# Harmonic layer: reordering the Scalar engine's per-chunk work so that the harmonics are copied to PSUM one chunk ahead

A Trainium2 kernel in raw Bass, reviewed for correctness before it was run.

## The reference

~~~python
import numpy as np
import jax
import jax.numpy as jnp
def _softmax(x, axis=-1):
    return jax.nn.softmax(x, axis=axis)
def _gelu(x):
    return jax.nn.gelu(x, approximate=True)
def _silu(x):
    return jax.nn.silu(x)
def _sigmoid(x):
    return jax.nn.sigmoid(x)
def _layernorm(x, axis=-1, eps=1e-05):
    m = jnp.mean(x, axis=axis, keepdims=True)
    v = jnp.var(x, axis=axis, keepdims=True)
    return (x - m) / jnp.sqrt(v + eps)
def _scatter_add(tgt, idx, src, axis=0):
    return tgt.at[idx].add(src)
def _segment_sum(src, seg, n):
    return jax.ops.segment_sum(src, seg, n)
kernel_name = 'mk_gnn_preln_d4_gnn_r16_fb955f'
def setup_inputs(seed: int=0):
    np.random.seed(seed)
    _w = jnp.asarray
    def _rec_inputs():
        import jax
        import jax.numpy as jnp
        _gk = jax.random.key(seed)
        x = -0.0009044 + 1 * jax.random.normal(jax.random.fold_in(_gk, 1), (6250, 32), jnp.float32)
        src = jax.random.randint(jax.random.fold_in(_gk, 2), (200000,), 0, 6250, jnp.int32)
        dst = jnp.minimum((6250 * jax.random.uniform(jax.random.fold_in(_gk, 3), (200000,)) ** 2.0).astype(jnp.int32), 99999)
        _o = jnp.argsort(dst, stable=True)
        src = src[_o]
        dst = dst[_o]
        edge_attr_3 = -0.000451519 + 1.00018 * jax.random.normal(jax.random.fold_in(_gk, 12), (200000, 3), jnp.float32)
        edge_attr_32 = -9.77346e-05 + 0.999888 * jax.random.normal(jax.random.fold_in(_gk, 13), (200000, 32), jnp.float32)
        return (x, src, dst, edge_attr_3, edge_attr_32)
    x, src, dst, edge_attr_3, edge_attr_32 = _rec_inputs()
    def _L0_gnn_setup():
        import jax, jax.numpy as jnp
        import numpy as np
        def real_sh_l3(vec):
            r = jnp.sqrt(jnp.sum(vec * vec, axis=-1, keepdims=True))
            v = vec / jnp.maximum(r, jnp.asarray(1e-12, vec.dtype))
            x, y, z = (v[:, 0], v[:, 1], v[:, 2])
            x2, y2, z2 = (x * x, y * y, z * z)
            C0 = 0.28209479177387814
            C1 = 0.4886025119029199
            Y = [jnp.full_like(x, C0), C1 * y, C1 * z, C1 * x, 1.0925484305920792 * x * y, 1.0925484305920792 * y * z, 0.31539156525252005 * (3.0 * z2 - 1.0), 1.0925484305920792 * x * z, 0.5462742152960396 * (x2 - y2), 0.5900435899266435 * y * (3.0 * x2 - y2), 2.890611442640554 * x * y * z, 0.4570457994644658 * y * (5.0 * z2 - 1.0), 0.3731763325901154 * z * (5.0 * z2 - 3.0), 0.4570457994644658 * x * (5.0 * z2 - 1.0), 1.445305721320277 * z * (x2 - y2), 0.5900435899266435 * x * (x2 - 3.0 * y2)]
            return jnp.stack(Y, axis=-1)
        key = jax.random.key(seed)
        k1, k2, k3, k4, k5 = jax.random.split(key, 5)
        n_atoms, hidden, num_irreps, out_ch = (3125, 32, 16, 32)
        n_edges = 50000
        node_features = jax.random.normal(k1, (n_atoms, hidden), dtype=jnp.float32)
        edge_vectors = jax.random.normal(k2, (n_edges, 3), dtype=jnp.float32)
        edge_index = jax.random.randint(k3, (2, n_edges), 0, n_atoms, dtype=jnp.int64)
        fan_in = hidden * num_irreps
        W = jax.random.normal(k4, (fan_in, out_ch), dtype=jnp.float32) / np.sqrt(fan_in)
        b = jax.random.normal(k5, (out_ch,), dtype=jnp.float32) * 0.01
        return {'node_features': node_features, 'edge_vectors': edge_vectors, 'edge_index': edge_index, 'W': W, 'b': b}
    _L0_gnn_all = _L0_gnn_setup()
    _L0_gnn_in = {k: v for k, v in _L0_gnn_all.items() if k in ('W', 'b')}
    del _L0_gnn_all
    def _L1_gnn_setup():
        import jax, jax.numpy as jnp
        import numpy as np
        N_NODES = 3125
        DEG = 16
        N_HEAD = 4
        F_IN = 32
        F_OUT = 32
        key = jax.random.key(seed)
        k_h, k_w, k_fw, k_fb = jax.random.split(key, 4)
        h = jax.random.normal(k_h, (N_NODES, F_IN), dtype=jnp.float32)
        src = jnp.repeat(jnp.arange(N_NODES, dtype=jnp.int64), DEG)
        offs = (jnp.arange(DEG, dtype=jnp.int64) + 1) * 97
        dst = (src.reshape(N_NODES, DEG) + offs[None, :]).reshape(-1) % N_NODES
        edge_index = jnp.stack([src, dst], axis=0)
        gain = 1.414
        bound_w = gain * np.sqrt(6.0 / (F_IN + F_OUT))
        w = jax.random.uniform(k_w, (N_HEAD, F_IN, F_OUT), jnp.float32, -bound_w, bound_w)
        bound_fc = np.sqrt(1.0 / (2 * F_OUT))
        fc_w = jax.random.uniform(k_fw, (1, 2 * F_OUT), jnp.float32, -bound_fc, bound_fc)
        fc_b = jax.random.uniform(k_fb, (1,), jnp.float32, -bound_fc, bound_fc)
        bias = jnp.zeros((F_OUT,), jnp.float32)
        return {'h': h, 'edge_index': edge_index, 'w': w, 'fc_w': fc_w, 'fc_b': fc_b, 'bias': bias}
    _L1_gnn_all = _L1_gnn_setup()
    _L1_gnn_in = {k: v for k, v in _L1_gnn_all.items() if k in ('w', 'fc_w', 'fc_b', 'bias')}
    del _L1_gnn_all
    def _L2_gnn_setup():
        import jax, jax.numpy as jnp
        import numpy as np
        EPS_DENOM = 1e-07
        EPS_NORM = 1e-05
        def _fcnn(x, W1, b1, W2, b2):
            return jax.nn.relu(x @ W1 + b1) @ W2 + b2
        key = jax.random.key(seed)
        N, E, D, H = (6250, 100000, 32, 128)
        ks = jax.random.split(key, 11)
        node_features = jax.random.normal(ks[0], (N, D), jnp.float32)
        edge_features = jax.random.normal(ks[1], (E, D), jnp.float32)
        edge_index = jax.random.randint(ks[2], (2, E), 0, N, dtype=jnp.int64)
        sD = 1.0 / np.sqrt(D)
        sH = 1.0 / np.sqrt(H)
        W1a = jax.random.normal(ks[3], (D, H), jnp.float32) * sD
        b1a = jax.random.normal(ks[4], (H,), jnp.float32) * sD
        W2a = jax.random.normal(ks[5], (H, D), jnp.float32) * sH
        b2a = jax.random.normal(ks[6], (D,), jnp.float32) * sH
        W1b = jax.random.normal(ks[7], (D, H), jnp.float32) * sD
        b1b = jax.random.normal(ks[8], (H,), jnp.float32) * sD
        W2b = jax.random.normal(ks[9], (H, D), jnp.float32) * sH
        b2b = jax.random.normal(ks[10], (D,), jnp.float32) * sH
        return dict(node_features=node_features, edge_features=edge_features, W1a=W1a, b1a=b1a, W2a=W2a, b2a=b2a, W1b=W1b, b1b=b1b, W2b=W2b, b2b=b2b, edge_index=edge_index)
    _L2_gnn_all = _L2_gnn_setup()
    _L2_gnn_in = {k: v for k, v in _L2_gnn_all.items() if k in ('W1a', 'b1a', 'W2a', 'b2a', 'W1b', 'b1b', 'W2b', 'b2b')}
    del _L2_gnn_all
    def _L3_gnn_setup():
        import jax, jax.numpy as jnp
        import numpy as np
        N_NODES = 6250
        N_EDGES = 25000
        D = 32
        EH = 128
        STEPS = 6
        def _gru_cell(x, h, wih, whh, bih, bhh):
            gi = x @ wih.T + bih
            gh = h @ whh.T + bhh
            ir, iz, inn = jnp.split(gi, 3, axis=-1)
            hr, hz, hn = jnp.split(gh, 3, axis=-1)
            r = jax.nn.sigmoid(ir + hr)
            z = jax.nn.sigmoid(iz + hz)
            n = jnp.tanh(inn + r * hn)
            return (1.0 - z) * n + z * h
        key = jax.random.key(seed)
        ks = jax.random.split(key, 12)
        s = 0.05
        return {'n_feat': jax.random.normal(ks[0], (N_NODES, D), jnp.float32), 'e_feat': jax.random.normal(ks[1], (N_EDGES, D), jnp.float32), 'src': jax.random.randint(ks[2], (N_EDGES,), 0, N_NODES, jnp.int32), 'dst': jax.random.randint(ks[3], (N_EDGES,), 0, N_NODES, jnp.int32), 'lin0_w': jax.random.normal(ks[4], (D, D), jnp.float32) * s, 'lin0_b': jnp.zeros((D,), jnp.float32), 'en1_w': jax.random.normal(ks[5], (EH, D), jnp.float32) * s, 'en1_b': jnp.zeros((EH,), jnp.float32), 'en2_w': jax.random.normal(ks[6], (D * D, EH), jnp.float32) * s, 'en2_b': jnp.zeros((D * D,), jnp.float32), 'conv_bias': jnp.zeros((D,), jnp.float32), 'gru_wih': jax.random.normal(ks[7], (3 * D, D), jnp.float32) * s, 'gru_whh': jax.random.normal(ks[8], (3 * D, D), jnp.float32) * s, 'gru_bih': jnp.zeros((3 * D,), jnp.float32), 'gru_bhh': jnp.zeros((3 * D,), jnp.float32)}
    _L3_gnn_all = _L3_gnn_setup()
    _L3_gnn_in = {k: v for k, v in _L3_gnn_all.items() if k in ('lin0_w', 'lin0_b', 'en1_w', 'en1_b', 'en2_w', 'en2_b', 'conv_bias', 'gru_wih', 'gru_whh', 'gru_bih', 'gru_bhh')}
    del _L3_gnn_all
    return {'x': x, 'src': src, 'dst': dst, 'edge_attr_3': edge_attr_3, 'edge_attr_32': edge_attr_32, 'L0_gnn_W': _L0_gnn_in['W'], 'L0_gnn_b': _L0_gnn_in['b'], 'L1_gnn_w': _L1_gnn_in['w'], 'L1_gnn_fc_w': _L1_gnn_in['fc_w'], 'L1_gnn_fc_b': _L1_gnn_in['fc_b'], 'L1_gnn_bias': _L1_gnn_in['bias'], 'L2_gnn_W1a': _L2_gnn_in['W1a'], 'L2_gnn_b1a': _L2_gnn_in['b1a'], 'L2_gnn_W2a': _L2_gnn_in['W2a'], 'L2_gnn_b2a': _L2_gnn_in['b2a'], 'L2_gnn_W1b': _L2_gnn_in['W1b'], 'L2_gnn_b1b': _L2_gnn_in['b1b'], 'L2_gnn_W2b': _L2_gnn_in['W2b'], 'L2_gnn_b2b': _L2_gnn_in['b2b'], 'L3_gnn_lin0_w': _L3_gnn_in['lin0_w'], 'L3_gnn_lin0_b': _L3_gnn_in['lin0_b'], 'L3_gnn_en1_w': _L3_gnn_in['en1_w'], 'L3_gnn_en1_b': _L3_gnn_in['en1_b'], 'L3_gnn_en2_w': _L3_gnn_in['en2_w'], 'L3_gnn_en2_b': _L3_gnn_in['en2_b'], 'L3_gnn_conv_bias': _L3_gnn_in['conv_bias'], 'L3_gnn_gru_wih': _L3_gnn_in['gru_wih'], 'L3_gnn_gru_whh': _L3_gnn_in['gru_whh'], 'L3_gnn_gru_bih': _L3_gnn_in['gru_bih'], 'L3_gnn_gru_bhh': _L3_gnn_in['gru_bhh']}
def reference(x, src, dst, edge_attr_3, edge_attr_32, L0_gnn_W, L0_gnn_b, L1_gnn_w, L1_gnn_fc_w, L1_gnn_fc_b, L1_gnn_bias, L2_gnn_W1a, L2_gnn_b1a, L2_gnn_W2a, L2_gnn_b2a, L2_gnn_W1b, L2_gnn_b1b, L2_gnn_W2b, L2_gnn_b2b, L3_gnn_lin0_w, L3_gnn_lin0_b, L3_gnn_en1_w, L3_gnn_en1_b, L3_gnn_en2_w, L3_gnn_en2_b, L3_gnn_conv_bias, L3_gnn_gru_wih, L3_gnn_gru_whh, L3_gnn_gru_bih, L3_gnn_gru_bhh):
    import jax
    import jax.numpy as jnp
    def _L0_gnn_ref(node_features, edge_vectors, edge_index, W, b):
        import jax, jax.numpy as jnp
        import numpy as np
        def real_sh_l3(vec):
            r = jnp.sqrt(jnp.sum(vec * vec, axis=-1, keepdims=True))
            v = vec / jnp.maximum(r, jnp.asarray(1e-12, vec.dtype))
            x, y, z = (v[:, 0], v[:, 1], v[:, 2])
            x2, y2, z2 = (x * x, y * y, z * z)
            C0 = 0.28209479177387814
            C1 = 0.4886025119029199
            Y = [jnp.full_like(x, C0), C1 * y, C1 * z, C1 * x, 1.0925484305920792 * x * y, 1.0925484305920792 * y * z, 0.31539156525252005 * (3.0 * z2 - 1.0), 1.0925484305920792 * x * z, 0.5462742152960396 * (x2 - y2), 0.5900435899266435 * y * (3.0 * x2 - y2), 2.890611442640554 * x * y * z, 0.4570457994644658 * y * (5.0 * z2 - 1.0), 0.3731763325901154 * z * (5.0 * z2 - 3.0), 0.4570457994644658 * x * (5.0 * z2 - 1.0), 1.445305721320277 * z * (x2 - y2), 0.5900435899266435 * x * (x2 - 3.0 * y2)]
            return jnp.stack(Y, axis=-1)
        n_atoms = node_features.shape[0]
        sources, targets = (edge_index[0], edge_index[1])
        Y = real_sh_l3(edge_vectors)
        msg = node_features[sources][:, :, None] * Y[:, None, :]
        agg = jax.ops.segment_sum(msg, targets, num_segments=n_atoms)
        out = agg.reshape(n_atoms, -1) @ W + b
        return out
    def _L1_gnn_ref(h, edge_index, w, fc_w, fc_b, bias):
        import jax, jax.numpy as jnp
        import numpy as np
        N_NODES = 3125
        DEG = 16
        N_HEAD = 4
        F_IN = 32
        F_OUT = 32
        n_head, f_in, f_out = w.shape
        n = h.shape[0]
        src, dst = (edge_index[0], edge_index[1])
        hp = jnp.einsum('nf,hfo->hno', h, w)
        w_src = fc_w[0, :f_out]
        w_dst = fc_w[0, f_out:]
        a_src = jnp.einsum('hnf,f->hn', hp, w_src)
        a_dst = jnp.einsum('hnf,f->hn', hp, w_dst)
        e = a_src[:, src] + a_dst[:, dst] + fc_b[0]
        e = jax.nn.leaky_relu(e, negative_slope=0.2)
        seg_max = jax.ops.segment_max(e.T, src, num_segments=n)
        e = jnp.exp(e - seg_max.T[:, src])
        seg_sum = jax.ops.segment_sum(e.T, src, num_segments=n)
        att = e / seg_sum.T[:, src]
        msg = att[:, :, None] * hp[:, dst, :]
        agg = jax.vmap(lambda m: jax.ops.segment_sum(m, src, num_segments=n))(msg)
        out = agg.mean(axis=0) + bias
        return out
    def _L2_gnn_ref(node_features, edge_features, W1a, b1a, W2a, b2a, W1b, b1b, W2b, b2b, edge_index):
        import jax, jax.numpy as jnp
        import numpy as np
        EPS_DENOM = 1e-07
        EPS_NORM = 1e-05
        def _fcnn(x, W1, b1, W2, b2):
            return jax.nn.relu(x @ W1 + b1) @ W2 + b2
        x = node_features
        N = x.shape[0]
        h1 = _fcnn(x, W1a, b1a, W2a, b2a)
        h2 = _fcnn(x, W1b, b1b, W2b, b2b)
        s = jax.nn.sigmoid(edge_features)
        seg = jnp.concatenate([edge_index[0], edge_index[1]])
        nbr = jnp.concatenate([edge_index[1], edge_index[0]])
        s2 = jnp.concatenate([s, s], axis=0)
        denom = EPS_DENOM + jax.ops.segment_sum(s2, seg, num_segments=N)
        msg = s2 / denom[seg] * h2[nbr]
        agg = jax.ops.segment_sum(msg, seg, num_segments=N)
        h = h1 + agg
        mu = jnp.mean(h, axis=-1, keepdims=True)
        var = jnp.var(h, axis=-1, keepdims=True)
        hn = (h - mu) * jax.lax.rsqrt(var + EPS_NORM)
        return x + jax.nn.relu(hn)
    def _L3_gnn_ref(n_feat, e_feat, src, dst, lin0_w, lin0_b, en1_w, en1_b, en2_w, en2_b, conv_bias, gru_wih, gru_whh, gru_bih, gru_bhh):
        import jax, jax.numpy as jnp
        import numpy as np
        N_NODES = 6250
        N_EDGES = 25000
        D = 32
        EH = 128
        STEPS = 6
        def _gru_cell(x, h, wih, whh, bih, bhh):
            gi = x @ wih.T + bih
            gh = h @ whh.T + bhh
            ir, iz, inn = jnp.split(gi, 3, axis=-1)
            hr, hz, hn = jnp.split(gh, 3, axis=-1)
            r = jax.nn.sigmoid(ir + hr)
            z = jax.nn.sigmoid(iz + hz)
            n = jnp.tanh(inn + r * hn)
            return (1.0 - z) * n + z * h
        n_nodes = n_feat.shape[0]
        out = jax.nn.relu(n_feat @ lin0_w.T + lin0_b)
        h = out
        eh = jax.nn.relu(e_feat @ en1_w.T + en1_b)
        w_e = (eh @ en2_w.T + en2_b).reshape(-1, D, D)
        for _ in range(STEPS):
            msg = jnp.einsum('ei,eio->eo', out[src], w_e)
            agg = jax.ops.segment_sum(msg, dst, num_segments=n_nodes) + conv_bias
            m = jax.nn.relu(agg)
            h = _gru_cell(m, h, gru_wih, gru_whh, gru_bih, gru_bhh)
            out = h
        return out
    edge_index = jnp.stack([src, dst])
    h = jnp.maximum(_layernorm(x, axis=-1), 0.0)
    x = x + _L0_gnn_ref(h, edge_attr_3, edge_index, L0_gnn_W, L0_gnn_b)
    h = jnp.maximum(_layernorm(x, axis=-1), 0.0)
    x = x + _L1_gnn_ref(h, edge_index, L1_gnn_w, L1_gnn_fc_w, L1_gnn_fc_b, L1_gnn_bias)
    h = jnp.maximum(_layernorm(x, axis=-1), 0.0)
    x = x + _L2_gnn_ref(h, edge_attr_32, L2_gnn_W1a, L2_gnn_b1a, L2_gnn_W2a, L2_gnn_b2a, L2_gnn_W1b, L2_gnn_b1b, L2_gnn_W2b, L2_gnn_b2b, edge_index)
    h = jnp.maximum(_layernorm(x, axis=-1), 0.0)
    x = x + _L3_gnn_ref(h, edge_attr_32, src, dst, L3_gnn_lin0_w, L3_gnn_lin0_b, L3_gnn_en1_w, L3_gnn_en1_b, L3_gnn_en2_w, L3_gnn_en2_b, L3_gnn_conv_bias, L3_gnn_gru_wih, L3_gnn_gru_whh, L3_gnn_gru_bih, L3_gnn_gru_bhh)
    return x
_drawn_inputs = setup_inputs
def setup_inputs(seed=0):
    import zlib
    import numpy as np
    out = dict(_drawn_inputs(seed))
    spreads = {'L1_gnn_bias': (0.0, 0.1),
     'L3_gnn_lin0_b': (0.0, 0.1),
     'L3_gnn_en1_b': (0.0, 0.1),
     'L3_gnn_en2_b': (0.0, 0.1),
     'L3_gnn_conv_bias': (0.0, 0.1),
     'L3_gnn_gru_bih': (0.0, 0.1),
     'L3_gnn_gru_bhh': (0.0, 0.1)}
    factors = {'L0_gnn_b': 8.0, 'L1_gnn_fc_w': 3.331}
    for name, (base, spread) in spreads.items():
        noise = np.random.default_rng([zlib.crc32(name.encode()), seed]).standard_normal(out[name].shape)
        drawn = base * np.exp(spread * noise) if base else spread * noise
        out[name] = jnp.asarray(drawn.astype(out[name].dtype))
    for name, factor in factors.items():
        out[name] = (out[name] * factor).astype(out[name].dtype)
    return out
~~~

## The kernel before

This version passed the check below.

Parts that the change does not touch are left out, as marked.

~~~python
import concourse.bass as bass
from concourse import mybir
from contextlib import ExitStack
F32 = mybir.dt.float32
I32 = mybir.dt.int32
I16 = mybir.dt.int16
ALU = mybir.AluOpType
ACT = mybir.ActivationFunctionType
AXX = mybir.AxisListType.X
P = 128
D = 32
ROW = 40
W_SRC, W_DST, W_SLO, W_DLO, W_A3, W_A32 = 0, 1, 2, 3, 4, 7
NY = 16
HEADS = 4
EH = 128
STEPS = 6
U = 4
Q = 4
JOIN = 4
SUB = 32
NEAR = 4
EROW = 136
E_ONE, E_SRC, E_DST, E_TO = EH, EH + 1, EH + 2, EH + 6
TAIL = EROW - EH
RING = 8
# ... lines 27 to 39 left out
def shapes(n_nodes, n_edges):
# ... lines 41 to 64 left out
    return k
def each_turn(engine, first, end, turn, join=JOIN):
    whole = (end - first) // join
    if whole:
# ... lines 69 to 73 left out
def semaphores(k, ctx, prefix=""):
    def make(name):
        handle = ctx.enter_context(k.nc.semaphore(prefix + name))
# ... lines 77 to 79 left out
def rows_of(ap, p=P):
    return ap.rearrange("(b p) f -> p b f", p=p)
def spread(vector, parts=P):
    return vector.rearrange("(a f) -> a f", a=1).to_broadcast([parts, vector.shape[0]])
def column(vector):
# ... lines 85 to 106 left out
def load_and_prepare(k, a):
    nc = k.nc
    with ExitStack() as ctx:
        sb = lambda n, s, d=F32: ctx.enter_context(nc.sbuf_tensor(n, s, d))
# ... lines 111 to 123 left out
        tp = ctx.enter_context(nc.psum_tensor("prep_tp", [P, 4, 512], F32))
# ... lines 125 to 220 left out
def place_tiles(k, sb, nc, ctx, s):
# ... lines 222 to 231 left out
    mask = sb("mask", [P, T1]) if s else ctx.enter_context(nc.psum_tensor(f"mask{s}", [P, 2048], F32))
    sums = ctx.enter_context(nc.psum_tensor(f"count_sums{s}", [P, 512], F32))
# ... lines 234 to 292 left out
def place_edges(k, a):
    nc, s = k.nc, 1
    T1 = k.TC + 1
    with ExitStack() as ctx:
        sb = lambda n, sh, d=F32: ctx.enter_context(nc.sbuf_tensor(f"p1_{n}", sh, d))
# ... lines 298 to 331 left out
def refine_tiles(k, ctx):
    nc = k.nc
    f = Kit()
    NT, NB, NW = k.NT, k.NB, k.NW
# ... lines 336 to 342 left out
    sb = lambda n, sh, d=F32: ctx.enter_context(nc.sbuf_tensor(f"f_{n}", sh, d))
# ... lines 344 to 364 left out
    f.ps = ctx.enter_context(nc.psum_tensor("f_ps", [P, 4096], F32))
# ... lines 366 to 439 left out
def refine_rank(k, dve, f):
# ... lines 441 to 468 left out
    def mark(n, after):
        if after:
            dve.wait_ge(f.counted if n < KINDS else f.placed, after)
        v.tensor_scalar(mask[n % KINDS % 2], f.kind, float(n % KINDS), None, ALU.is_equal).then_inc(f.masked, 1)
    for n in range(KINDS):
# ... lines 474 to 557 left out
def sort_edges(k, a, s):
    nc = k.nc
    C = 11
    turns = k.TC // (2 * C)
    assert turns * 2 * C == k.TC
    with ExitStack() as ctx:
        sb = lambda n, sh, d=F32: ctx.enter_context(nc.sbuf_tensor(f"s{s}_{n}", sh, d))
# ... lines 565 to 573 left out
        EACH = C * 16
# ... lines 575 to 603 left out
        def _(pe):
            if s:
                count_up(k, pe, count, sums, counted, summed)
            else:
                refine_sum(k, pe, f)
        @block.vector
        def _(dve):
# ... lines 611 to 613 left out
            if s:
                place_key(k, dve, Steps(dve, steps), 0, tiles, counted, summed, numbered, table)
            else:
                refine_rank(k, dve, f)
        @block.gpsimd
        def _(pool):
# ... lines 620 to 624 left out
            if s:
                number_tiles(k, pool, tile_no, numbered)
            else:
                refine_number(k, f)
            pool.wait_ge(k.padded, 2 * Q * Q * 16)
# ... lines 630 to 641 left out
        def _(act):
            a_ = nc.scalar
            def pack(h, at, n, parts=P):
                a_.activation(rows[h][0:parts, 0:n, 0:4], k.words[0:parts, at, :], ACT.Copy)
                a_.activation(rows[h][0:parts, 0:n, W_A3:W_A3 + 3], attr3[0:parts, at, :], ACT.Copy)
                a_.activation(to[h][0:parts, 0:n], k.place[s][0:parts, at], ACT.Copy).then_inc(packed, 1)
            def turn(i, opening=False):
                for h in range(2):
                    if not opening:
                        act.wait_ge(sent[h], EACH * i + base[h])
                        act.sem_inc(free, 1)
# ... lines 653 to 662 left out
def read_sorted(k):
    nc = k.nc
    C = k.NT // Q // Q
    with ExitStack() as ctx:
        sb = lambda n, s, d=F32: ctx.enter_context(nc.sbuf_tensor(n, s, d))
# ... lines 668 to 672 left out
        t = sb("harm_t", [P, C, 6])
        harm = [sb(f"harm{h}", [P, C, NY]) for h in range(2)]
        rows_in = [sem(f"sorted_in{h}") for h in range(2)]
        squared, rooted = sem("vec_squared"), sem("vec_rooted")
# ... lines 677 to 679 left out
        K = 8
# ... lines 681 to 689 left out
        def _(act):
            with act.Fori(0, n // 2) as i:
                for h in range(2):
                    act.wait_ge(squared, 2 * i + h + 1)
                    nc.scalar.activation(t[:, :, 0], t[:, :, 0], ACT.Sqrt).then_inc(rooted, 1)
                    act.wait_ge(made, 2 * i + h + 1)
                    act.dma_start(k.harm_dram.rearrange("p (t j) -> p t j", j=NY)[:, bass.ds((2 * i + h) * C, C), :],
                                  harm[h][:, :, :]).then_inc(stored, 16)
                    act.wait_ge(stored, (2 * i + h + 3) * 16)
        @block.vector
        def _(dve):
# ... lines 701 to 705 left out
            with dve.Fori(0, n // 2) as i:
                for h in range(2):
# ... lines 708 to 737 left out
                    dve.wait_ge(stored, 16 * c + 16)
                    o = lambda j: harm[h][:, :, j]
                    v.memset(o(0), 0.28209479177387814)
                    for j, w in ((1, y), (2, z), (3, x)):
# ... lines 742 to 757 left out
def project_nodes(k, name, src, rhs, width, sinks, sink, finish=None, store=None):
    nc, G = k.nc, k.G
    with ExitStack() as ctx:
        sb = lambda n, s, d=F32: ctx.enter_context(nc.sbuf_tensor(f"{name}_{n}", s, d))
        pb = lambda n, s: ctx.enter_context(nc.psum_tensor(f"{name}_{n}", s, F32))
# ... lines 763 to 765 left out
        copied, turned, flattened = sem("copied"), sem("turned"), sem("flattened")
        multiplied, sunk, steps, stored = sem("multiplied"), sem("sunk"), sem("steps"), sem("stored")
        block = ctx.enter_context(nc.Block())
        @block.gpsimd
# ... lines 770 to 774 left out
        def _(pe):
            pe.sem_inc(turned, 1)
            with pe.Fori(0, k.NG) as g:
# ... lines 778 to 783 left out
                for j in range(G):
                    last = nc.tensor.matmul(product[:, j * width:(j + 1) * width], flat[:, j * P:(j + 1) * P],
                                            rhs, start=True, stop=True)
                last.then_inc(multiplied, 1)
        @block.scalar
        def _(act):
            act.sem_inc(multiplied, 1)
            with act.Fori(0, k.NG) as g:
                act.wait_ge(turned, g + 2)
                act.wait_ge(multiplied, g + 1)
                nc.scalar.activation(flat[:, :], turned_ps[:, 0:G * P], ACT.Copy).then_inc(flattened, 1)
        @block.vector
        def _(dve):
# ... lines 797 to 799 left out
            with dve.Fori(0, k.NG) as g:
                dve.wait_ge(multiplied, g + 2)
                turn = step.turn(g, sinks)
                sink(nc.vector, turn, bass.ds(g * G, G), taken)
# ... lines 804 to 816 left out
def harmonic_table(k):
    nc, G = k.nc, k.G
    with ExitStack() as ctx:
        sb = lambda n, s, d=F32: ctx.enter_context(nc.sbuf_tensor(n, s, d))
        sem = semaphores(k, ctx)
        group, flat, wide = sb("t0_group", [P, G, D]), sb("t0_flat", [D, G * P]), sb("t0_wide", [P, 2, G, NY * D])
        turned_ps = ctx.enter_context(nc.psum_tensor("t0_turned", [D, 1024], F32))
        product = ctx.enter_context(nc.psum_tensor("t0_product", [P, 6, 512], F32))
        copied, turned, flattened = sem("t0_copied"), sem("t0_turned_s"), sem("t0_flattened")
        multiplied, taken, stored = sem("t0_multiplied"), sem("t0_taken"), sem("t0_stored")
        out = rows_of(k.harm_table)
        block = ctx.enter_context(nc.Block())
# ... lines 829 to 834 left out
        def _(pe):
            pe.sem_inc(turned, 1)
            pe.sem_inc(taken, 6)
            with pe.Fori(0, k.NG) as g:
# ... lines 839 to 843 left out
                for j in range(G):
                    pe.wait_ge(taken, g * G + j + (6 if j == 0 else 1))
                    nc.tensor.matmul(product[:, j % 6, :], flat[:, j * P:(j + 1) * P], k.w0[:, :],
                                     start=True, stop=True).then_inc(multiplied, 1)
        @block.scalar
        def _(act):
            with act.Fori(0, k.NG) as g:
                act.wait_ge(turned, g + 2)
                act.wait_ge(taken, g * G + 6)
                nc.scalar.activation(flat[:, :], turned_ps[:, 0:G * P], ACT.Copy).then_inc(flattened, 1)
        @block.vector
        def _(dve):
            dve.sem_inc(stored, 16)
            for g in range(k.NG):
                if g >= 1:
                    dve.wait_ge(stored, g * 16)
                for j in range(G):
                    dve.wait_ge(multiplied, g * G + j + 1)
                    nc.vector.tensor_copy(wide[:, g % 2, j, :], product[:, j % 6, :]).then_inc(taken, 1)
        @block.sync
# ... lines 864 to 868 left out
def gather_all(k, pool, s, free, copied, passed, started, index, table, into, landed, base, before=0, written=None):
    g = k.nc.gpsimd
    fills = before // (k.TURNS * Q) * (2 * k.TURNS + 1)
    def fill(h, t):
        pool.sem_inc(passed, 1)
        g.tensor_copy(index[h][:, :], k.other[s][:, bass.ds(t, 2 * U)]).then_inc(copied, 1)
    def turn(i, opening=False):
        for q in range(Q):
            pool.wait_ge(free, i * Q + (q + before + 1))
# ... lines 878 to 886 left out
            if q == 0:
                if base or not opening:
                    for other in (2, 3):
                        pool.wait_ge(landed[other], i * (16 * U) + base)
# ... lines 891 to 899 left out
    turn(0, opening=True)
    each_turn(pool, 1, k.TURNS, turn)
    pool.wait_ge(copied, fills + (2 * k.TURNS + 1))
def one_hot_away(k, s, c, hot, near):
# ... lines 904 to 908 left out
def blocks_of(k, engine, s, c):
    _, at = k.nc.values_load_multi_w_load_instructions(
        k.tile_block[0:1, s, bass.ds(c * U + U, U)], engines=(engine.engine,), min_val=0, max_val=k.NB - 1,
        skip_runtime_bounds_check_because="the block of a tile is its node's number divided by 128, and NB blocks hold all nodes")
    return at
def harmonic_layer(k):
    nc, s = k.nc, 1
    with ExitStack() as ctx:
        sb = lambda n, sh, d=F32: ctx.enter_context(nc.sbuf_tensor(n, sh, d))
        pb = lambda n, sh: ctx.enter_context(nc.psum_tensor(n, sh, F32))
        sem = semaphores(k, ctx)
        index = [sb(f"h_index{h}", [P, 2 * U], I32) for h in range(2)]
        got = [sb(f"h_got{q}", [P, U, NY * D]) for q in range(Q)]
        harm = [sb(f"h_harm{q}", [P, U, NY]) for q in range(Q)]
        attr = [sb(f"h_attr{q}", [P, U, D]) for q in range(Q)]
        hot = [sb(f"h_hot{q}", [P, U, P]) for q in range(Q)]
        msg = [sb(f"h_msg{q}", [P, U, D]) for q in range(Q)]
        hidden = [sb(f"h_hidden{q}", [P, U * EH]) for q in range(Q)]
        turned = [sb(f"h_turned{q}", [D + 1, U * P]) for q in range(2)]
        product = [sb(f"h_product{h}", [P, U, NY * D]) for h in range(2)]
        big, small = sb("ln_big1", [P, k.NB, D]), sb("ln_small1", [P, 2, k.NB])
        sums = pb("h_sums", [P, 2048])
        turned_ps = pb("h_turned_ps", [D, U * P])
        harm_ps = [pb(f"h_harm_ps{h}", [P, 512]) for h in range(2)]
        hidden_ps = pb("h_hidden_ps", [P, U * P])
        free, copied, passed, started = (sem(f"h_{n}") for n in ("free", "copied", "passed", "started"))
        landed, base = k.landed, k.landed_base
        loaded = [sem(f"h_loaded{q}") for q in range(Q)]
        stored = [sem(f"h_stored{q}") for q in range(Q)]
        near, made, flipped, flat = sem("h_near"), sem("h_made"), sem("h_flipped"), sem("h_flat")
        hidden_done, hidden_made, multiplied, msg_made = sem("h_hid_done"), sem("h_hid_made"), sem("h_multiplied"), sem("h_msg_made")
        spread, ones_set = sem("h_spread"), sem("h_ones_set")
        steps, squares_summed, scaled = sem("h_steps"), sem("squares_summed1"), sem("scaled1")
        rows = k.edges[s].rearrange("(p t) w -> p t w", p=P)
        block = ctx.enter_context(nc.Block())
        @block.sync
        def _(sp):
            def turn(i):
                for q in range(Q):
                    c = i * Q + q
                    sp.wait_ge(free, c + 1)
                    sp.dma_start(harm[q][:, :, :], k.harm_dram.rearrange("p (t j) -> p t j", j=NY)[:, bass.ds(c * U, U), :]).then_inc(loaded[q], 16)
                    sp.dma_start(attr[q][:, :, :], rows[:, bass.ds(c * U, U), W_A32:W_A32 + D]).then_inc(loaded[q], 16)
            each_turn(sp, 0, k.TURNS, turn)
        @block.gpsimd
        def _(pool):
            gather_all(k, pool, s, multiplied, copied, passed, started, index, k.harm_table, got, landed, base)
        @block.scalar
        def _(act):
            for q in range(Q):
                act.sem_inc(stored[q], 16)
            act.sem_inc(flat, 1)
            act.sem_inc(hidden_made, 1)
            def turn(i):
                for q in range(Q):
                    c = i * Q + q
                    act.wait_ge(free, c + 1)
                    one_hot_away(k, s, c, hot[q], near)
                    act.wait_ge(multiplied, c + (Q - 1))
                    act.wait_ge(loaded[q], 32 * i + 32)
                    nc.scalar.activation(harm_ps[q % 2][:, 0:U * NY], harm[q][:, :, :].rearrange("p u j -> p (u j)"), ACT.Copy).then_inc(spread, 1)
                    act.wait_ge(flipped, c + 1)
                    nc.scalar.activation(turned[q % 2][0:D, :], turned_ps[:, :], ACT.Copy).then_inc(flat, 1)
                    act.wait_ge(near, c + 1)
                    one_hot_of(k, hot[q]).then_inc(made, 1)
                    act.wait_ge(hidden_done, c + 1)
                    act.wait_ge(stored[q], 16 * i + 16)
                    nc.scalar.activation(hidden[q][:, :], hidden_ps[:, :], ACT.Relu).then_inc(hidden_made, 1)
                    act.wait_ge(hidden_made, c + 2)
                    act.dma_start(k.hid_dram[:, bass.ds(c * (U * EH), U * EH)], hidden[q][:, :]).then_inc(stored[q], 16)
            each_turn(act, 0, k.TURNS, turn)
            for q in range(Q):
                act.wait_ge(stored[q], 16 * (k.TURNS + 1))
            layernorm_root(k, act, small, squares_summed, scaled)
        @block.tensor
        def _(pe):
            pe.sem_inc(free, Q)
            zero_psum(k, sums, 4, steps)
            def flip(i, q):
                pe.wait_ge(loaded[q], 32 * i + 32)
                pe.wait_ge(flat, i * Q + (q + 1))
                for u in range(U):
                    last = nc.tensor.transpose(turned_ps[:, u * P:(u + 1) * P], attr[q][:, u, :], k.ident[:, :])
                last.then_inc(flipped, 1)
            def hide(i, q):
                pe.wait_ge(flat, i * Q + (q + 2))
                pe.wait_ge(hidden_made, i * Q + (q + 1))
                for u in range(U):
                    last = nc.tensor.matmul(hidden_ps[:, u * EH:(u + 1) * EH], turned[q % 2][:, u * P:(u + 1) * P],
                                            k.en1[:, :], start=True, stop=True)
                last.then_inc(hidden_done, 1)
            def sum_up(i, q):
                c = i * Q + q
                at = blocks_of(k, pe, s, c)
                pe.wait_ge(made, c + 1)
                pe.wait_ge(msg_made, c + 3)
                for u in range(U):
                    last = nc.tensor.matmul(sums[:, bass.ds(at[u] * D, D)], hot[q][:, u, :], msg[q][:, u, :],
                                            start=False, stop=True, skip_group_check=True)
                last.then_inc(free, 1)
            def turn(i, opening=False):
                for q in range(Q):
                    flip(i, q)
                    if q >= 1:
                        sum_up(i, q - 1)
                    elif not opening:
                        sum_up(i - 1, Q - 1)
                    hide(i, q)
            pe.wait_ge(ones_set, 2)
            turn(0, opening=True)
            each_turn(pe, 1, k.TURNS, turn)
            sum_up(k.TURNS - 1, Q - 1)
        @block.vector
        def _(dve):
            v = nc.vector
            for h in range(2):
                v.memset(turned[h][D:D + 1, :], 1.0).then_inc(ones_set, 1)
            dve.sem_inc(msg_made, 2)
            dve.sem_inc(multiplied, Q)
            def turn(i):
                for q in range(Q):
                    c = i * Q + q
                    dve.wait_ge(msg_made, c + 1)
                    dve.wait_ge(landed[q], i * (16 * U) + (base + 16 * U))
                    dve.wait_ge(spread, c + 1)
                    for u in range(U):
                        last = v.tensor_tensor(product[q % 2][:, u, :].rearrange("p (o j) -> p o j", j=NY),
                                               got[q][:, u, :].rearrange("p (o j) -> p o j", j=NY),
                                               harm_ps[q % 2][:, u * NY:(u + 1) * NY].unsqueeze(1).to_broadcast([P, D, NY]), ALU.mult)
                    last.then_inc(multiplied, 1)
                    dve.wait_ge(multiplied, c + (Q + 1))
                    dve.wait_ge(free, c + 1)
                    v.tensor_reduce(msg[q][:, :, :].rearrange("p u o -> p (u o)"),
                                    product[q % 2][:, :, :].rearrange("p u (o j) -> p (u o) j", j=NY), AXX, ALU.add).then_inc(msg_made, 1)
            each_turn(dve, 0, k.TURNS, turn)
            dve.wait_ge(free, k.TURNS * Q + Q)
            step = Steps(dve, steps, 1)
# ... lines 1046 to 1049 left out
def attention_tables(k):
    nc = k.nc
    with ExitStack() as ctx:
        sb = lambda n, s, d=F32: ctx.enter_context(nc.sbuf_tensor(n, s, d))
# ... lines 1054 to 1058 left out
        ps = ctx.enter_context(nc.psum_tensor("at_ps", [P, 512], F32))
        steps, ready, turned, reduced, spread_s, stored = (sem(f"at_{n}") for n in ("steps", "ready", "turned", "reduced", "spread", "stored"))
        half = k.scores[:, :, HEADS:2 * HEADS]
        block = ctx.enter_context(nc.Block())
# ... lines 1063 to 1087 left out
def attention_maxima(k):
    nc, s = k.nc, 0
    HALF, PAIRS, F = U // 2, 2, D + HEADS
    with ExitStack() as ctx:
        sb = lambda n, sh, d=F32: ctx.enter_context(nc.sbuf_tensor(n, sh, d))
        pb = lambda n, sh: ctx.enter_context(nc.psum_tensor(n, sh, F32))
# ... lines 1094 to 1104 left out
        stored = [sem(f"m_stored{q}") for q in range(Q)]
        near, made, shifted, diag_made, spread_s, taken, kept = (sem(f"m_{n}") for n in ("near", "made", "shifted", "diag_made", "spread", "taken", "kept"))
        block = ctx.enter_context(nc.Block())
        @block.sync
        def _(sp):
            def turn(i):
                for q in range(Q):
                    c = i * Q + q
                    sp.wait_ge(landed[q], i * (16 * U) + (base + 16 * U))
                    sp.dma_start(k.near_rows[:, bass.ds(c * (U * F), U * F)],
                                 got[q][:, :, :].rearrange("p u f -> p (u f)")).then_inc(stored[q], 16)
            each_turn(sp, 0, k.TURNS, turn)
            for q in range(Q):
                sp.wait_ge(stored[q], 16 * (k.TURNS + 1))
# ... lines 1119 to 1124 left out
        def _(act):
            nc.scalar.activation(ident_ps[:, 0:P], k.ident[:, :], ACT.Copy).then_inc(ident_made, 1)
            def turn(i):
                for q in range(Q):
# ... lines 1129 to 1132 left out
                    one_hot_of(k, hot[q]).then_inc(made, 1)
            each_turn(act, 0, k.TURNS, turn)
        @block.tensor
        def _(pe):
            pe.sem_inc(spread_s, Q * PAIRS)
            def turn(i):
                for q in range(Q):
                    c = i * Q + q
                    pe.wait_ge(made, c + 1)
                    for h in range(PAIRS):
# ... lines 1143 to 1147 left out
                        last.then_inc(spread_s, 1)
            each_turn(pe, 0, k.TURNS, turn)
        @block.vector
        def _(dve):
            v = nc.vector
            wide = [P, HALF * HEADS, P]
            def shift(i, q):
                v.tensor_scalar(moved[:, q % 2, :, :], got[q][:, :, D:F], k.least[:, 0:1], None, ALU.add).then_inc(shifted, 1)
            def spread(i, q, h):
                dve.wait_ge(shifted, i * Q + (Q + q + 1))
                v.tensor_tensor(diag[q % 2 * PAIRS + h][:, :, :, :].rearrange("p u h e -> p (u h) e"),
# ... lines 1159 to 1166 left out
            def keep(i, q):
# ... lines 1168 to 1170 left out
                for u in range(U):
                    to = k.most[:, bass.ds(at[u], 1), :].rearrange("p a h -> p (a h)")
                    v.tensor_tensor(to, to, best[q % 2][:, u * HEADS:(u + 1) * HEADS], ALU.max).then_inc(kept, 1)
                    dve.wait_ge(kept, c * U + (u + 1))
            def turn(i, first=False):
                for q in range(Q):
                    before = (i, q - 1) if q >= 1 else (i - 1, Q - 1)
                    some = q >= 1 or not first
                    dve.wait_ge(landed[q], i * (16 * U) + (base + 16 * U))
                    shift(i, q)
                    for h in range(PAIRS):
                        if some:
                            take(*before, h)
                        spread(i, q, h)
                    if some:
                        keep(*before)
# ... lines 1187 to 1189 left out
            turn(0, first=True)
            each_turn(dve, 1, k.TURNS, turn)
            for h in range(PAIRS):
                take(k.TURNS - 1, Q - 1, h)
            keep(k.TURNS - 1, Q - 1)
    k.landed_base += 1 * k.TURNS * 16 * U
def attention_scores(k):
    nc = k.nc
    with ExitStack() as ctx:
        steps = semaphores(k, ctx)("own_steps")
        own_t = ctx.enter_context(nc.sbuf_tensor("own_t", [P, k.NB, HEADS], F32))
# ... lines 1201 to 1211 left out
def attention_layer(k):
    nc, s, W = k.nc, 0, HEADS * D + HEADS
    F = D + HEADS
    chunks = k.TURNS * Q
    with ExitStack() as ctx:
        sb = lambda n, sh, d=F32: ctx.enter_context(nc.sbuf_tensor(n, sh, d))
        pb = lambda n, sh: ctx.enter_context(nc.psum_tensor(n, sh, F32))
# ... lines 1219 to 1235 left out
        K = 4
        block = ctx.enter_context(nc.Block())
        def ago(i, q, n):
            return (i, q - n) if q >= n else (i - 1, q - n + Q)
        @block.sync
        def _(sp):
            def turn(i, opening=False):
                for q in range(Q):
                    c = i * Q + q
                    sp.wait_ge(loaded, c + 1)
                    sp.dma_start(got[q][:, :, :].rearrange("p u f -> p (u f)"),
                                 k.near_rows[:, bass.ds(c * (U * F), U * F)]).then_inc(fetched[q], 16)
                    if not opening:
                        sp.wait_ge(scattered[q], i * (16 * U))
                    sp.dma_start(inner[q][:, :, 0:EH], k.hid_dram[:, bass.ds(c * (U * EH), U * EH)].rearrange("p (u f) -> p u f", u=U)
# ... lines 1251 to 1253 left out
            turn(0, opening=True)
            each_turn(sp, 1, k.TURNS, turn)
        @block.gpsimd
        def _(pool):
            g_ = nc.gpsimd
            def turn(i):
                for q in range(Q):
                    pool.wait_ge(inner_in[q], i * 32 + 32)
                    pool.sem_inc(scattering, 1)
                    for u in range(U):
                        to = inner[q][:, u, E_TO:E_TO + 1].bitcast(I32)
                        g_.indirect_dma_start(k.fine_rows, bass.IndirectOffsetOnAxis(ap=to, axis=0),
                                              inner[q][:, u, :], None).then_inc(scattered[q], 16)
            each_turn(pool, 0, k.TURNS, turn)
            for q in range(Q):
                pool.wait_ge(scattered[q], k.TURNS * (16 * U))
        @block.scalar
        def _(act):
# ... lines 1272 to 1278 left out
            def flatten(i, q):
                c = i * Q + q
                act.wait_ge(turned, c + 1)
                a_.activation(cold[q % 2][:, :, :].rearrange("p u e -> p (u e)"), turned_ps[q % 2][:, :], ACT.Copy).then_inc(flat, 1)
            def power(i, q):
                act.wait_ge(scored, i * Q + (q + 3))
                a_.activation(load[q][:, :, HEADS * D:W], score[:, q % 2, :, :], ACT.Exp).then_inc(powered, 1)
            def turn(i, first=False, last=False):
                for q in range(Q):
                    flatten(i, q)
                    if not (last and q == Q - 1):
                        mark(*((i, q + 1) if q < Q - 1 else (i + 1, 0)))
                    if q >= 1 or not first:
                        power(*ago(i, q, 1))
            act.sem_inc(powered, 2)
            act.sem_inc(flat, 2)
            mark(0, 0)
            turn(0, first=True)
            each_turn(act, 1, k.TURNS - 1, turn)
            turn(k.TURNS - 1, last=True)
            power(k.TURNS - 1, Q - 1)
        @block.tensor
        def _(pe):
# ... lines 1302 to 1318 left out
            def sum_up(i, q):
# ... lines 1320 to 1324 left out
                last.then_inc(reached, 1)
            def turn(i, first=False):
                for q in range(Q):
                    turn_over(i, q)
                    if q >= 1 or not first:
                        fetch_own(*ago(i, q, 1))
                    if q >= 2 or not first:
                        sum_up(*ago(i, q, 2))
            pe.sem_inc(reached, Q)
# ... lines 1334 to 1339 left out
        def _(dve):
# ... lines 1341 to 1364 left out
            def add(i, q):
# ... lines 1366 to 1372 left out
                dve.sem_inc(added, 1)
            def turn(i, first=False):
                for q in range(Q):
                    if q >= 2 or not first:
# ... lines 1377 to 1393 left out
def attention_output(k):
    nc, G = k.nc, k.G
    with ExitStack() as ctx:
        sb = lambda n, s, d=F32: ctx.enter_context(nc.sbuf_tensor(n, s, d))
# ... lines 1398 to 1401 left out
        turned_ps = ctx.enter_context(nc.psum_tensor("o_turned", [P, 1024], F32))
        product = ctx.enter_context(nc.psum_tensor("o_product", [P, 512], F32))
        ready, turned, flattened, multiplied, steps = (sem(f"o_{n}") for n in ("ready", "turned_s", "flattened", "multiplied", "steps"))
        squares_summed, scaled = sem("squares_summed2"), sem("scaled2")
        K = G + 2
        block = ctx.enter_context(nc.Block())
        @block.vector
        def _(dve):
# ... lines 1410 to 1413 left out
            with dve.Fori(0, k.NG) as g:
# ... lines 1415 to 1420 left out
                dve.sem_inc(ready, 1)
                dve.wait_ge(multiplied, g + 1)
                x = k.X[:, bass.ds(g * G, G), :]
                turn(v.tensor_tensor(x, x, product[:, 0:G * D].rearrange("p (j f) -> p j f", f=D), ALU.add))
# ... lines 1425 to 1429 left out
        def _(pe):
            with pe.Fori(0, k.NG) as g:
# ... lines 1432 to 1436 left out
                for j in range(G):
                    last = nc.tensor.matmul(product[:, j * D:(j + 1) * D], flat[:, j * P:(j + 1) * P], k.w1[:, :], start=True, stop=True)
                last.then_inc(multiplied, 1)
        @block.scalar
        def _(act):
            with act.Fori(0, k.NG) as g:
                act.wait_ge(turned, g + 1)
                nc.scalar.activation(flat[:, :], turned_ps[:, 0:G * P], ACT.Copy).then_inc(flattened, 1)
            layernorm_root(k, act, small, squares_summed, scaled)
def node_networks(k):
    nc, G = k.nc, k.G
    half = G * P // 2
    with ExitStack() as ctx:
        sb = lambda n, s, d=F32: ctx.enter_context(nc.sbuf_tensor(n, s, d))
# ... lines 1451 to 1454 left out
        turned_ps = ctx.enter_context(nc.psum_tensor("n_turned", [D, 1024], F32))
        inner_ps = ctx.enter_context(nc.psum_tensor("n_inner_ps", [P, 2, 2, 512], F32))
        outer_ps = ctx.enter_context(nc.psum_tensor("n_outer_ps", [P, 2, 256], F32))
# ... lines 1458 to 1488 left out
        def _(act):
            with act.Fori(0, k.NG) as g:
                act.wait_ge(turned, g + 2)
                nc.scalar.activation(flat[:, :], turned_ps[:, 0:G * P], ACT.Copy).then_inc(flattened, 1)
                act.wait_ge(first_done, g + 1)
                for n in range(2):
# ... lines 1495 to 1509 left out
def gating_layer(k):
    nc, W = k.nc, 2 * D
    with ExitStack() as ctx:
        sb = lambda n, sh, d=F32: ctx.enter_context(nc.sbuf_tensor(n, sh, d))
        pb = lambda n, sh: ctx.enter_context(nc.psum_tensor(n, sh, F32))
# ... lines 1515 to 1584 left out
        def _(dve):
# ... lines 1586 to 1605 left out
            for s in range(2):
                def turn(i, opening=False):
                    for q in range(Q):
                        if q >= 1 or not opening:
# ... lines 1610 to 1627 left out
def edge_conditioned_layer(k, out):
    nc, G = k.nc, k.G
    chunks, B, IG = k.LAST, k.BATCHES, k.IGROUPS
    W = 2 * D
    FULL = EH + 1
    PER = P // NEAR
    EACH = PER // U
    PAIR = 2 * U
    LEAD = 3
    whole, rest = chunks // RING, chunks % RING
    PIECES = 5
    with ExitStack() as ctx:
        sb = lambda n, sh, d=F32: ctx.enter_context(nc.sbuf_tensor(n, sh, d))
# ... lines 1641 to 1659 left out
        outer_ps = ctx.enter_context(nc.psum_tensor("e_outer_ps", [P, 2048], F32))
        turn_ps = ctx.enter_context(nc.psum_tensor("e_turn_ps", [P, 1024], F32))
        sum_ps = ctx.enter_context(nc.psum_tensor("e_sum_ps", [P, 1024], F32))
# ... lines 1663 to 1674 left out
        OPENING = 4
# ... lines 1676 to 1686 left out
        def _(sp):
# ... lines 1688 to 1702 left out
            def arrive(r, i, q):
                n = r * (whole + (1 if q < rest else 0)) + i + 1
                sp.wait_ge(landed[q], n * (16 * U))
                sp.sem_inc(ready, 1)
            def turn(r, i, many=RING, opening=False):
                _, least = nc.values_load_multi_w_load_instructions(
                    free[0:1, bass.ds(i * RING, many)], engines=(sp.engine,), min_val=1, max_val=B + 4)
# ... lines 1710 to 1727 left out
        def _(pool):
            g_ = nc.gpsimd
            def fetch(r, i, q):
                pool.wait_ge(loaded[q], (r * (whole + (1 if q < rest else 0)) + i) * 16 + 16)
                pool.sem_inc(started, 1)
                for u in range(q * U, (q + 1) * U):
# ... lines 1734 to 1746 left out
        def _(act):
# ... lines 1748 to 1750 left out
            def take_outer(r, t, n):
# ... lines 1752 to 1757 left out
                a_.activation(outer[h][:, at:at + U, :],
                              outer_ps[:, n % 2 * 1024:(n % 2 + 1) * 1024].rearrange("p (x f) -> p x f", x=U)[:, :, 0:FULL],
                              ACT.Copy).then_inc(outer_out, 1)
            def take_turned(r, t, n):
                m, h = r * B + t * (2 * EACH) + n, n // EACH
# ... lines 1763 to 1766 left out
                a_.activation(turned[h][:, :, at:at + U * NEAR],
                              turn_ps[:, n % 2 * 512:(n % 2 + 1) * 512].rearrange("p (x i) -> p i x", i=D),
                              ACT.Copy).then_inc(turned_out, 1)
            def take_msg(r, t, h):
                g = r * IG + 2 * t + h
                act.wait_ge(summed, g + 3)
                act.wait_ge(added_up, g + 1)
                a_.activation(msg[h][:, :], msg_ps, ACT.Copy).then_inc(msg_out, 1)
            def turn(r, t, opening=False):
                for n in range(2 * EACH):
                    take_outer(r, t, n)
# ... lines 1778 to 1787 left out
            with act.Fori(0, STEPS) as r:
# ... lines 1789 to 1793 left out
                def flatten(g):
                    at = total[:, 0:k.NP].rearrange("d (w b j) -> d b w j", w=SUB, j=NEAR)[:, g * G:(g + 1) * G, :, :]
                    a_.activation(flat[g % 2][0:D, :].rearrange("d (b w j) -> d b w j", w=SUB, j=NEAR), at, ACT.Relu, bias=k.conv_b[:, 0:1])
                    act.wait_ge(r_turned, r * k.NG + (g + 1))
                    a_.activation(flat[g % 2][D:W, :], turned_ps[g % 2][0:D, :], ACT.Copy).then_inc(r_flat, 1)
                def squash(g):
                    act.wait_ge(r_done, r * k.NG + (g + 1))
# ... lines 1801 to 1827 left out
        def _(pe):
# ... lines 1829 to 1846 left out
            def sum_up(r, t, h, piece):
# ... lines 1848 to 1853 left out
                if piece == PIECES - 1:
                    pe.wait_ge(plain_made, g + 3)
                    t_.matmul(msg_ps, plain[h][:, :, :].rearrange("p x j -> p (x j)"), k.en2_b[:, :], start=False, stop=True).then_inc(summed, 1)
            def add_up(r, t, h):
                g = r * IG + 2 * t + h
# ... lines 1859 to 1861 left out
                t_.matmul(total_ps, msg[h][:, :], hot[h][:, :], start=True, stop=True).then_inc(added_up, 1)
            def turn(r, t, opening=False):
                for n in range(2 * EACH):
                    if n % 2 == 0:
# ... lines 1866 to 1914 left out
        def _(dve):
# ... lines 1916 to 1939 left out
            def add(r, t, h):
# ... lines 1941 to 1946 left out
                v.tensor_tensor(to, to, total_ps, ALU.add).then_inc(added, 1)
            def turn(r, t, opening=False):
                for n in range(2 * EACH):
                    if n % 2 == 0:
# ... lines 1951 to 1966 left out
            SETUP = step.n
# ... lines 1968 to 2005 left out
def build(nc, a, out):
    k = shapes(a["x"].shape[0], a["src"].shape[0])
    k.nc = nc
    dram = lambda n, s, d=F32: nc.dram_tensor(n, s, d).ap()
# ... lines 2010 to 2023 left out
    with ExitStack() as ctx:
        sb = lambda n, s, d=F32: ctx.enter_context(nc.sbuf_tensor(n, s, d))
# ... lines 2026 to 2037 left out
        k.landed = [ctx.enter_context(nc.semaphore(f"landed{q}")) for q in range(Q)]
        k.landed_last = [ctx.enter_context(nc.semaphore(f"landed_last{q}")) for q in range(RING)]
        k.sent = [ctx.enter_context(nc.semaphore(f"sent{h}")) for h in range(2)]
        k.padded = ctx.enter_context(nc.semaphore("padded"))
        k.landed_base = 0
        with ExitStack() as sorted_s:
            sb = lambda n, s, d=F32: sorted_s.enter_context(nc.sbuf_tensor(n, s, d))
# ... lines 2045 to 2047 left out
            with ExitStack() as inner:
                k.words = inner.enter_context(nc.sbuf_tensor("words", [P, k.TC + 1, 4], F32))
                k.place = [inner.enter_context(nc.sbuf_tensor("place0", [P, k.TC + 1], F32)), None]
                with ExitStack() as ranking:
                    k.pad = ranking.enter_context(nc.sbuf_tensor("pad", [P, k.NT // Q // Q, ROW], F32))
                    load_and_prepare(k, a)
                    k.place[1] = ranking.enter_context(nc.sbuf_tensor("place1", [P, k.TC + 1], F32))
                    k.hi = ranking.enter_context(nc.sbuf_tensor("hi", [P, 2, k.TC + 1], F32))
                    k.keys = ranking.enter_context(nc.sbuf_tensor("keys", [P, k.TC + 1], I32))
# ... lines 2057 to 2062 left out
            with ExitStack() as inner:
                k.scores, k.most, k.own, k.pooled = (
                    inner.enter_context(nc.sbuf_tensor(n, [P, k.NB, w], F32))
                    for n, w in (("scores", 2 * HEADS), ("most", HEADS), ("own", 2 * HEADS), ("pooled", HEADS * D + HEADS)))
                k.least = inner.enter_context(nc.sbuf_tensor("least", [P, 1], F32))
# ... lines 2068 to 2074 left out
            with ExitStack() as inner:
                k.first = inner.enter_context(nc.sbuf_tensor("first", [P, k.NB, D], F32))
# ... lines 2077 to 2083 left out
def kernel(**inputs):
# ... lines 2085 to 2089 left out
    a = {name: nc.dram_tensor(name, x.shape, mybir.dt.from_np(x.dtype), kind="ExternalInput").ap()
         for name, x in arrays.items()}
    out = nc.dram_tensor("out", arrays["x"].shape, F32, kind="ExternalOutput").ap()
# ... lines 2093 to 2095 left out
~~~

## The change

In `harmonic_layer` the Vector engine cannot multiply a chunk until the Scalar engine has copied that chunk's spherical harmonics into `harm_ps`. The change moves this copy into `show_harmonics` and issues it for chunk c+1 during chunk c, right after the one-hot is finished and before the wait for the hidden matmul. Chunk 0 is copied ahead of the loop, and the last turn is peeled off so that no copy is issued past the end. The Vector engine should then find its operand ready and not sit behind the Scalar engine's other waits.

~~~diff
--- before.py
+++ after.py
@@ -958,26 +958,31 @@
             for q in range(Q):
                 act.sem_inc(stored[q], 16)
             act.sem_inc(flat, 1)
             act.sem_inc(hidden_made, 1)
-            def turn(i):
+            def show_harmonics(i, q):
+                act.wait_ge(multiplied, i * Q + (q + Q - 1))
+                act.wait_ge(loaded[q], 32 * i + 32)
+                nc.scalar.activation(harm_ps[q % 2][:, 0:U * NY], harm[q][:, :, :].rearrange("p u j -> p (u j)"), ACT.Copy).then_inc(spread, 1)
+            def turn(i, last=False):
                 for q in range(Q):
                     c = i * Q + q
                     act.wait_ge(free, c + 1)
                     one_hot_away(k, s, c, hot[q], near)
-                    act.wait_ge(multiplied, c + (Q - 1))
-                    act.wait_ge(loaded[q], 32 * i + 32)
-                    nc.scalar.activation(harm_ps[q % 2][:, 0:U * NY], harm[q][:, :, :].rearrange("p u j -> p (u j)"), ACT.Copy).then_inc(spread, 1)
                     act.wait_ge(flipped, c + 1)
                     nc.scalar.activation(turned[q % 2][0:D, :], turned_ps[:, :], ACT.Copy).then_inc(flat, 1)
                     act.wait_ge(near, c + 1)
                     one_hot_of(k, hot[q]).then_inc(made, 1)
+                    if not (last and q == Q - 1):
+                        show_harmonics(*((i, q + 1) if q < Q - 1 else (i + 1, 0)))
                     act.wait_ge(hidden_done, c + 1)
                     act.wait_ge(stored[q], 16 * i + 16)
                     nc.scalar.activation(hidden[q][:, :], hidden_ps[:, :], ACT.Relu).then_inc(hidden_made, 1)
                     act.wait_ge(hidden_made, c + 2)
                     act.dma_start(k.hid_dram[:, bass.ds(c * (U * EH), U * EH)], hidden[q][:, :]).then_inc(stored[q], 16)
-            each_turn(act, 0, k.TURNS, turn)
+            show_harmonics(0, 0)
+            each_turn(act, 0, k.TURNS - 1, turn)
+            turn(k.TURNS - 1, last=True)
             for q in range(Q):
                 act.wait_ge(stored[q], 16 * (k.TURNS + 1))
             layernorm_root(k, act, small, squares_summed, scaled)
         @block.tensor
~~~

## The check

The check is the build for the chip, then a run in the instruction-level simulator with its race detector on. The run must end, and the outputs must be finite and agree with the reference within bounds. The ways it can end:

A. it passes
B. a data race: two accesses to the same memory (SBUF, PSUM or DRAM) that nothing orders, a PSUM bank conflict among them
C. a semaphore race: a wait that different increments can meet, or an increment or clear that is not ordered with a wait and can change what the wait sees
D. deadlock or hang: instructions wait on each other for ever, whether the build finds the cycle, the simulator stops, or the run times out
E. NaN or inf turns up in an output or on the way
F. wrong values: finite, but they differ from the reference by more than the check allows
G. a read of memory that was never written or still holds another tile's data, or an access out of bounds
H. the build refuses the kernel: no space, an operand or instruction that the hardware rules do not allow, or a check of the builder such as low-precision accumulation
I. the chip stops the program with an error

## The review, before the run

Write c for the current chunk (c = i·4 + q) and n = c+1 for the chunk that `show_harmonics` now serves.

**`harm_ps` reuse (highest risk).** The Scalar engine writes `harm_ps[n % 2]`, which the Vector engine last read for chunk n−2 = c−1. The Trainium skill's PSUM page says that two engines in one bank and quadrant at once collide, so this order must be exact.
- Before the change, the preceding `hidden_done` wait already implied it: `hide(c-1)` follows `sum_up(c-2)` on the Tensor engine. The same chain now reaches only chunk c−2, so the explicit wait carries the order alone.
- `multiplied` starts at Q = 4 and gains 1 per chunk. `act.wait_ge(multiplied, i * Q + (q + Q - 1))` asks for n+3, so n−1 chunks are done, namely 0 to n−2. That is exact.
- Only the last of the four `tensor_tensor` instructions increments. The gather already relies on the same increment for `got[q]`, with no slack.
- The other buffer, which may be in use for chunk c, is a separate [P, 512] fp32 tensor and so a separate bank. PSUM use is unchanged: 4+1+2+1 = 8 banks.

**`spread`.** There is one increment per chunk, in chunk order, all from the Scalar engine. The Vector engine waits for c+1. The lead is at most one chunk beyond the one being waited for, bounded by `multiplied` as before. The total stays at TURNS·Q: one before the loop, four per turn, and three in the last turn.

**`harm[q]` and `loaded[q]`.** Two loads of 16 each per turn match `32 * i + 32`. The next load of slot q needs `free` from `sum_up(n)`. That needs `msg` of chunk n, which needs `spread` of n, which is the completion of the read. The copy no longer follows its own `free` wait, but the load it waits for does.

**Deadlock.** At `show_harmonics` for c+1 the Scalar engine waits for two things.
- The load of c+1 needs `free >= c+2`, that is `sum_up(c-3)`. The Tensor engine ran it before `hide(c-2)`, which the Scalar engine has already consumed.
- The product of c−1 needs `spread >= c`, given during chunk c−2, and `landed`. The gather of c−1 needs the product of c−5. The earlier reduces need `free` only from `sum_up(c-6)` and before.
- Nothing here needs the Scalar engine's later Relu of chunk c. That Relu's `hidden_done` already needs `sum_up(c-1)` and so the product of c−1, so the new wait is no stronger than the one after it.

**Opening.** Chunk 0 asks `multiplied >= 3` and chunk 1 asks 4; the initial 4 meets both. Chunk 2 asks 5, the product of chunk 0, whose `spread` was given before the loop. `loaded` for chunks 0 to 3 is served by the initial `free` of 4.

**Loop ends.** `each_turn(act, 0, k.TURNS - 1, turn)` followed by `turn(k.TURNS - 1, last=True)` covers every turn once. The furthest copy issued inside the loop is for (TURNS−1, 0). `i + 1` on a loop value is the form the attention layer already uses for `mark`. The `stored` totals still match `16 * (k.TURNS + 1)`.

**Other buffers.** `turned`, `hot` and `hidden` keep their waits: `flipped`, `free` with `near`, and `hidden_done` with `stored`. None of them depended on the moved copy. `near` still has its explicit same-engine wait before `one_hot_of`.

**Shapes, values, numerics.** The copy has the same operands and 64 columns. Each `harm_ps` half is written before it is read. The arithmetic and its order are unchanged, so no NaN or drift can arise here.

The place that deserves the least trust is the `multiplied` threshold, since it went from implied to essential. The count closes it.

A 0.94, B 0.02, C 0.01, D 0.015, E 0.002, F 0.005, G 0.003, H 0.004, I 0.001.

Forecast: A.

## The result

The version passed the check. It also gave the right result on a Trainium2 chip.

## Which parts matter

Each of these was run through the same check:

- the change without its part at lines 967 to 969 (from `act.wait_ge(multiplied, c + (Q - 1))`) of the kernel before: failed with a data race ("RaceCondition: Single-core race (core 0) / WRITE(h_harm_ps0) without proper synchronization with prior op WRITE(h_harm_ps0) which is Activation instruction #931, but this WRITE is only synchronized with Activation instructions through #930. / Prior Instruction I-4088 : ACT Activation wait:S[h_loaded0]>=32 out=[dt.float32@h_harm_ps0_set:[[512, 128], [1, 64]]] in=[dt.float32@h_harm0_set:[[64, 128], [1, 64]], 0, 1, 0] func=ActivationFunctionType.Copy  update:S[h_spread]++1")
- the change without its part at lines 974 to 974 (from `act.wait_ge(hidden_done, c + 1)`) of the kernel before: deadlocked ("DeadlockException: Deadlock detected! / simulate(): machine quiescent with 9 timeline(s) still parked — deadlock: /   core 0 I-30561: parked on SemWait { wait: SyncWait { sync_type: semaphore, id: 185, ant_name: Some("h_free"), wait_mode: sem_ge_reg, wait_value: None, wait_reg: Some("SP_tmp_3373") }, receive_overhead_ns: 0 }")

## Why

The version passed the check and gave the right result on a Trainium2 chip. Below, c is the Scalar engine's chunk, c = i·4 + q, and n = c + 1 is the chunk that `show_harmonics` serves from inside it.

**Reuse of `harm_ps`.** The Scalar engine writes `harm_ps[n % 2]`; the Vector engine last read that buffer for chunk n − 2.
- The order comes from `act.wait_ge(multiplied, i * Q + (q + Q - 1))`. Taken at chunk n it asks for n + 3. `multiplied` opens at 4 and gains one per chunk, so products 0 to n − 2 are done, exactly what is needed.
- The same wait orders the two copies into one buffer. The Vector engine passed `dve.wait_ge(spread, c + 1)` for chunk n − 2 before it multiplied, so that older copy had completed.
- Nothing else in the new place is strong enough for the order after the Vector engine's read. The last `hidden_done` wait passed is chunk c − 1's. On the Tensor engine `hide(c-1)` follows `sum_up(c-2)`, and that reaches only product c − 2 = n − 3.
- A threshold one lower would let the copy overwrite harmonics still being multiplied (not run).

**Removing the old copy.** With lines 967 to 969 kept, chunk 0 is copied twice: by `show_harmonics(0, 0)`, then by the old lines in the first trip. The old waits at c = 0, `multiplied` ≥ 3 and `loaded[0]` ≥ 32, are already met, and neither says that the first copy has completed. The run failed with a race between two writes of `h_harm_ps0`. The printed prior write waits for `S[h_loaded0]>=32`, which fits `show_harmonics(0, 0)`. Program order on one engine was not accepted as an order.

**Issuing the next copy.** Without the part inserted before line 974, only chunk 0 is ever copied, and `spread` stops at 1.
- The Vector engine parks at chunk 1 on `spread` ≥ 2.
- The Tensor engine parks in `sum_up` of chunk 1 on `msg_made` ≥ 4, where the value is 2 + 1 = 3.
- `free` stands at 4 + 1 = 5, so the sync engine passes chunk 4 and parks at chunk 5 on `free` ≥ 6. The tool shows an SP register wait on `h_free`, which agrees; it does not print the value.

So every chunk needs exactly one copy and one increment of `spread`. The passing code has one before the loop, four per turn and three in the peeled turn: 4·TURNS.

**No cycle from the earlier position.** In code order the new wait stands before `act.wait_ge(hidden_done, c + 1)`. That later wait needs `hide(c)`, which follows `sum_up(c-1)`, which needs product c − 1. The new wait for product c − 1 is therefore no stronger. The load of c + 1 needs `sum_up(c-3)`, which the Tensor engine issued before `hide(c-2)`, already consumed.

**The last turn.** The guard `if not (last and q == Q - 1):` stops a copy for chunk 4·TURNS. Such a copy would wait for `loaded[0]` ≥ 32·TURNS + 32, but only 32·TURNS is ever given, so the Scalar engine would hang (not run).

**Source buffer.** `harm[q]` is reloaded only after `free` from `sum_up(n)`, which needs the product of n, which needs `spread` of n. The copy has then finished reading.

**Not settled.** Neither partial run changes the `multiplied` threshold, the peeling or the opening copy. That the threshold is the smallest safe one rests on the count. Nothing shown says whether the kernel became faster.

## On a chip

This version was also run on a Trainium2 chip and its result was right, so on that run the chip agreed with the simulator pass. The Trainium skill's PSUM page says that the chip does not hold back two engines in one bank and quadrant but raises an error and may return wrong data; that the Scalar and Vector engines stay apart in `harm_ps` rests on the `multiplied` and `spread` waits in the code.

## The review in hindsight

The forecast was right. The step that decided it was the one under `harm_ps` reuse: it saw that the `hidden_done` chain, which used to cover the reuse, now "reaches only chunk c−2", and then counted that the explicit wait "asks for n+3, so n−1 chunks are done". Looking only at whether the wait was still present would not have shown that it had become the sole order.

The deadlock step also held. It compared the new wait with the `hidden_done` wait after it and found it no stronger. The run without the inserted copy agrees with the count of `spread` as TURNS·Q from the other side: with increments missing it deadlocked.

One small gap: the review spoke of the buffer's last reader and not of its last writer. The run with the old copy kept failed on write against write on one engine. The same threshold covers both, through `spread`, so the conclusion does not change, but the second pair deserved its own line.

## What to carry to other kernels

When a producer's step is moved a chunk earlier, list which waits before it had implied the buffer's reuse order, and recount what the remaining wait gives at the new index. Check the last writer of the buffer as well as the last reader: two writes from one engine with no completed semaphore between them were reported as a race. Then count one increment per chunk over the opening, the loop and the peeled end; leaving out the copies after chunk 0 deadlocked here.
